# A change to a kernel

A Trainium2 kernel in raw Bass. Each change is traced through the code before it is run; then its result is given, and at the end why.

## The inputs

The reference program's inputs, by name, type and shape:

~~~text
L0_attn_x: float32 [32, 256, 128]
L0_attn_Wq: float32 [128, 128]
L0_attn_bq: float32 [128]
L0_attn_Wk: float32 [128, 128]
L0_attn_bk: float32 [128]
L0_attn_Wv: float32 [128, 128]
L0_attn_bv: float32 [128]
L0_attn_Wo: float32 [128, 128]
L0_attn_bo: float32 [128]
L0_attn_prior_lambda: float32 []
L0_ffn_gate_w: float32 [12, 128]
L0_ffn_expert_bias: float32 [12]
L0_ffn_w1: float32 [8, 256, 128]
L0_ffn_w2: float32 [8, 128, 256]
~~~

## The kernel

This version passes the check below. Parts that the changes do not touch are left out, as marked.

~~~python
from contextlib import ExitStack
import concourse.bass as bass
from concourse import mybir
F32 = mybir.dt.float32
F32R = mybir.dt.float32r
BF16 = mybir.dt.bfloat16
ALU = mybir.AluOpType
ACT = mybir.ActivationFunctionType
AX = mybir.AxisListType
P = 128
def wait(eng, sem, value):
    if not (isinstance(value, int) and value <= 0):
        eng.wait_ge(sem, value)
def alone(eng, waits_met):
    eng.sem_inc(waits_met, 1)
def bc(ap, axis, n):
    ap = ap.unsqueeze(axis)
    shape = list(ap.shape)
    shape[axis] = n
    return ap.broadcast_to(shape)
def build(nc, x, wq, bq, wk, bk, wv, bv, wo, bo, lam, gate, ebias, w1, w2, ident, prior, out, reach):
    N, D = x.shape
    E = gate.shape[1]
    FE = w1.shape[1] // 256
    L = prior.shape[0]
    H, HD = 16, 8
    TILES = N // P
    BT = 4
    BLK = BT * P
    NB = TILES // BT
    NBATCH = N // L
    SPARE = BT
    G, J = 4, 4
    KT = L // P
    QSCALE = float(HD) ** -0.5
    EPS = 1e-5
    LOWEST = -3.0e38
    HS = 4
    LAG = 2
    assert D == P and FE * 256 == w1.shape[1] and KT == 2 and G * J == H and E == 12
    with ExitStack() as ctx:
        def sb(name, shape, dt=F32):
            return ctx.enter_context(nc.sbuf_tensor(name, shape, dt))
        def sem(name):
            return ctx.enter_context(nc.semaphore(name))
# ... lines 46 to 115 left out
        a_xt_lo = sb("a_xt_lo", [P, L], BF16)
        q_op = sb("q_op", [P, 2, G, L], BF16)
        k_op = sb("k_op", [P, 2, G, L], BF16)
        q_sel = sb("q_sel", [P, 2, 2 * L], BF16)
        k_sel = sb("k_sel", [P, 2, 2 * L], BF16)
        v_op = sb("v_op", [P, 2, KT, H, 32])
# ... lines 122 to 131 left out
        banks = ctx.enter_context(nc.psum_tensor("banks", [P, 8, 512], F32))
# ... lines 133 to 141 left out
        def ffn_sems(k):
            names = ("stats_done var_ready rstd_ready rstd_step norm_step xn_ready xn_turned xtf_ready xt_step "
                     "xt_ready up_done h_ready lo_dve lo_pool down_done y_added gate_done "
                     "logits_read route_step gap_ready tanh_ready weight_step zero_step zero_added").split()
            return {n: sem(f"f{k}_{n}") for n in names}
        F = [ffn_sems(1), ffn_sems(2)]
        A = {n: sem(f"a_{n}") for n in (
            "stats_done var_ready rstd_ready rstd_step norm_step xn_ready xn_turned xt_hi_ready xt_ready "
            "k_done k_sel_ready k_ready q_done q_sel_ready q_ready v_done v_ready "
            "raw_done max_done max_step cols_ready cols_turned shift_ready "
            "st_done exp_done pv_done ot_ready ot_turned rden_step o_ready "
            "on_turned o_hi_ready o_ready2 proj_done biased x_added").split()}
        def tile_cols(t, n=1):
            return x_all[:, bass.ds(t * D, n * D)]
        block = ctx.enter_context(nc.Block())
        @block.sync
        def _(sp):
# ... lines 159 to 177 left out
            with sp.Fori(0, NB) as b:
                sp.wait_ge(F[1]["zero_added"], b + 1)
                sp.dma_start(out_tiles[:, bass.ds(b * BT, BT), :],
                             xv[:, bass.ds(b * BT, BT), :]).then_inc(out_stored, 16)
            sp.wait_ge(out_stored, 16 * NB)
        @block.tensor
        def _(pe):
            U, Y, TX, GL = (0, 1, 2, 3), (4, 5), 6, 7
            def ffn_look_ahead(S, b):
                wait(pe, S["xn_ready"], b + 1)
                wait(pe, S["xtf_ready"], b)
                for t in range(BT):
                    mm = pe.transpose(banks[:, TX, bass.ts(t, P)], xn[:, t, :], ident_f[:])
                mm.then_inc(S["xn_turned"], 1)
            def ffn_logits(S, b):
                wait(pe, S["xtf_ready"], b + 1)
                wait(pe, S["logits_read"], b)
                for t in range(BT):
                    mm = pe.matmul(banks[:, GL, bass.ts(t, E)], xt_f[:, bass.ts(t, P)], gate_t[:],
                                   start=True, stop=True)
                mm.then_inc(S["gate_done"], 1)
            def ffn_up(S, b, e, par):
                for half in range(2):
                    c = 2 * e + half
                    wait(pe, S["h_ready"], 2 * FE * b + c - 3)
                    o = banks[:, U[c % 4], :]
                    pe.matmul(o, w1_hi[:, c, :], xt_hi[:, par, :], start=True, stop=False)
                    pe.matmul(o, w1_hi[:, c, :], xt_lo[:, par, :], start=False, stop=False)
                    pe.matmul(o, w1_lo[:, c, :], xt_hi[:, par, :], start=False,
                              stop=True).then_inc(S["up_done"], 1)
            def ffn_down(S, b, e):
# ... lines 209 to 213 left out
                for t in range(BT):
                    o = banks[:, Y[e % 2], bass.ts(t, P)]
                    for half in range(2):
                        c = 2 * e + half
                        hi, lo = h_hi[:, e % HS, half, bass.ts(t, P)], h_lo[:, e % HS, half, bass.ts(t, P)]
                        pe.matmul(o, hi, w2_hi[:, c, :], start=half == 0, stop=False)
                        pe.matmul(o, hi, w2_lo[:, c, :], start=False, stop=False)
                        mm = pe.matmul(o, lo, w2_hi[:, c, :], start=False, stop=half == 1)
                mm.then_inc(S["down_done"], 1)
            def ffn_turn(S, b, par, before=True):
                wait(pe, S["xt_ready"], b + 1)
                for e in range(FE):
                    ffn_up(S, b, e, par)
                    if e == 5:
                        ffn_look_ahead(S, b + 1)
                    if e == LAG and not before:
                        pe.wait_ge(ffn_ready, 2)
                    if e >= LAG:
# ... lines 232 to 236 left out
            def ffn(S):
                ffn_look_ahead(S, 0)
                ffn_logits(S, 0)
                pe.wait_ge(ffn_ready, 1)
                ffn_turn(S, 0, 0, before=False)
                with pe.Fori(0, NB // 2 - 1) as i:
                    ffn_turn(S, 2 * i + 1, 1)
                    ffn_turn(S, 2 * i + 2, 0)
                ffn_turn(S, NB - 1, 1)
                for e in range(FE - LAG, FE):
                    ffn_down(S, NB - 1, e)
            pe.wait_ge(consts_in, 16)
            pe.wait_ge(gate_in, 32)
            ffn(F[0])
            ST, MX, PV, M = (0, 1), (2, 3), (4, 5), (6, 7)
            pe.wait_ge(attn_ready, 1)
            pe.wait_ge(attn_pool_ready, 1)
            pe.wait_ge(F[0]["y_added"], FE * NB)
            for which in range(2):
                for g in range(G):
                    mm = pe.matmul(banks[:, M[1], G * which + g:G * which + g + 1],
                                   bias_f[:, which, J * g:J * g + J, :].rearrange("p j c -> p (j c)"),
                                   ident_f[0:1, 0:1], start=True, stop=True)
            mm.then_inc(bias_turned, 1)
            pe.wait_ge(bias_ready, 1)
            def project(o, w_hi, w_lo, g2, done):
                for k in range(2):
                    g = 2 * g2 + k
                    cols = o[:, bass.ts(k, L)]
                    wh = w_hi[:, J * g:J * g + J, :].rearrange("p j c -> p (j c)")
                    wl = w_lo[:, J * g:J * g + J, :].rearrange("p j c -> p (j c)")
                    pe.matmul(cols, wh, a_xt_hi[:], start=True, stop=False)
                    pe.matmul(cols, wh, a_xt_lo[:], start=False, stop=False)
                    mm = pe.matmul(cols, wl, a_xt_hi[:], start=False, stop=True)
                mm.then_inc(done, 1)
            def raw_scores(b, par, v):
                gp, qt, j = v // 8, v % 8 // 4, v % 4
                wait(pe, A["q_ready"], 2 * b + gp + 1)
                wait(pe, A["k_ready"], 2 * b + gp + 1)
                wait(pe, A["max_done"], 16 * b + v - 1)
                for k in range(2):
                    r, g = 32 * j, 2 * gp + k
                    mm = pe.matmul(banks[:, MX[v % 2], bass.ts(k, L)],
                                   q_op[r:r + 32, par, g, bass.ts(qt, P)], k_op[r:r + 32, par, g, :],
                                   start=True, stop=True)
                mm.then_inc(A["raw_done"], 1)
            def scores(b, par, u):
                gp, kt, j = u // 8, u % 8 // 4, u % 4
                wait(pe, A["shift_ready"], 2 * b + gp + 1)
                wait(pe, A["exp_done"], 16 * b + u - 1)
                o = banks[:, ST[u % 2], :]
                o = banks[:, ST[u % 2], :].rearrange("p (k c) -> p k c", k=2)
                for k in range(2):
                    r, g = 32 * j, 2 * gp + k
                    pe.matmul(o[:, k, :], k_op[r:r + 32, par, g, bass.ts(kt, P)], q_op[r:r + 32, par, g, :],
                              start=k == 0, stop=True, skip_group_check=True)
                c0, c1 = max(0, kt * P - reach), min(L, kt * P + P + reach)
                pe.matmul(o[:, :, c0:c1], ident_r[:], bc(prior_hi[:, kt, c0:c1], 1, 2),
                          start=False, stop=True, skip_group_check=True)
                mm = pe.matmul(o[:, :, c0:c1], ident_r[:], bc(prior_lo[:, kt, c0:c1], 1, 2),
                               start=False, stop=True, skip_group_check=True)
                mm.then_inc(A["st_done"], 1)
            def weighted(b, par, w):
                gp, kt, k = w // 4, w % 4 // 2, w % 2
                wait(pe, A["exp_done"], 16 * b + 4 * (w // 2) + 4)
                if w == 0:
                    wait(pe, A["v_ready"], b + 1)
                    wait(pe, A["ot_ready"], 2 * b - 1)
                if w == 4:
                    wait(pe, A["ot_ready"], 2 * b)
                for j in range(J):
                    mm = pe.matmul(banks[32 * j:32 * j + 32, PV[gp], bass.ts(k, L)],
                                   v_op[:, par, kt, J * (2 * gp + k) + j, :],
                                   probs[:, w // 2 % 2, j, bass.ts(k, L)],
                                   start=kt == 0 and k == 0, stop=kt == 1, skip_group_check=True)
                mm.then_inc(A["pv_done"], 1)
            def turn_cols(b, par, gp):
                wait(pe, A["cols_ready"], 2 * b + gp + 1)
                o = banks[:, M[gp], :].bitcast(BF16)
                for k in range(2):
                    for qt in range(KT):
                        mm = pe.transpose(o[:, bass.ts(2 * k + qt, P)],
                                          max_cols[:, gp, k, qt].rearrange("p j c -> p (j c)"), ident_h[:])
                mm.then_inc(A["cols_turned"], 1)
            def turn_tokens(b):
                wait(pe, A["xn_ready"], b + 1)
                wait(pe, A["v_ready"], b)
                for t in range(KT):
                    mm = pe.transpose(banks[:, M[1], bass.ts(t, P)], a_xn[:, t, :], ident_f[:])
                mm.then_inc(A["xn_turned"], 1)
            def turn(b, par, ahead=True, main=True, behind=True):
                nxt = 1 - par
                for u in range(16):
                    if main:
                        scores(b, par, u)
                    if u < 5 and main:
                        raw_scores(b, par, 11 + u)
                    if u >= 5 and ahead:
                        raw_scores(b + 1, nxt, u - 5)
                    if u in (5, 6, 9, 10, 13, 14) and main:
                        weighted(b, par, 2 * ((u - 5) // 4) + (u - 5) % 4)
                    if u in (1, 2) and behind:
                        weighted(b - 1, nxt, 5 + u)
                    if u == 1 and ahead:
                        wait(pe, A["xt_ready"], b + 2)
                        project(banks[:, M[1], :], wk_hi, wk_lo, 0, A["k_done"])
                    if u == 2 and ahead:
                        wait(pe, A["shift_ready"], 2 * b + 1)
                        project(banks[:, M[0], :], wq_hi, wq_lo, 0, A["q_done"])
                    if u in (4, 5) and behind:
                        qt = u - 4
                        wait(pe, A["ot_ready"], 2 * b)
                        if qt == 0:
                            if ahead:
                                wait(pe, A["k_ready"], 2 * b + 3)
                            elif main:
                                wait(pe, A["xt_ready"], NBATCH + 1)
                            else:
                                wait(pe, A["shift_ready"], 2 * NBATCH)
                        if qt == 1:
                            if ahead:
                                wait(pe, A["q_ready"], 2 * b + 3)
                            elif main:
                                wait(pe, A["shift_ready"], 2 * b + 1)
                            else:
                                wait(pe, A["biased"], b - 1)
                        for g in range(G):
                            mm = pe.transpose(banks[:, M[1 - qt], bass.ts(g, P)],
                                              ot_sb[:, g, bass.ts(qt, P)], ident_f[:])
                        mm.then_inc(A["ot_turned"], 1)
                    if u == 6 and main:
                        if behind:
                            wait(pe, A["o_ready"], 2 * b - 1)
                        else:
                            wait(pe, A["k_ready"], 2 * b + 3)
                        turn_cols(b, par, 1)
                    if u == 8 and ahead:
                        if main:
                            wait(pe, A["shift_ready"], 2 * b + 2)
                        else:
                            wait(pe, A["k_ready"], 2 * b + 3)
                        project(banks[:, M[1], :], wk_hi, wk_lo, 1, A["k_done"])
                    if u == 9 and behind:
                        wait(pe, A["o_ready"], 2 * b)
                        for t in range(KT):
                            mm = pe.transpose(banks[:, M[0], bass.ts(t, P)], o_n[:, t, :], ident_f[:])
                        mm.then_inc(A["on_turned"], 1)
                    if u == 10 and ahead:
                        wait(pe, A["k_ready"], 2 * b + 4)
                        project(banks[:, M[1], :], wq_hi, wq_lo, 1, A["q_done"])
                    if u == 11 and behind:
                        wait(pe, A["o_ready2"], b)
                        for t in range(KT):
                            o = banks[:, M[0], bass.ts(t, P)]
                            pe.matmul(o, o_hi[:, bass.ts(t, P)], wo_hi[:], start=True, stop=False)
                            pe.matmul(o, o_hi[:, bass.ts(t, P)], wo_lo[:], start=False, stop=False)
                            mm = pe.matmul(o, o_lo[:, bass.ts(t, P)], wo_hi[:], start=False, stop=True)
                        mm.then_inc(A["proj_done"], 1)
                    if u == 12 and ahead:
                        wait(pe, A["q_ready"], 2 * b + 4)
                        for t in range(KT):
                            o = banks[:, M[1], bass.ts(t, P)]
                            pe.matmul(o, a_xt_hi[:, bass.ts(t, P)], wv_hi[:], start=True, stop=False)
                            pe.matmul(o, a_xt_hi[:, bass.ts(t, P)], wv_lo[:], start=False, stop=False)
                            mm = pe.matmul(o, a_xt_lo[:, bass.ts(t, P)], wv_hi[:], start=False, stop=True)
                        mm.then_inc(A["v_done"], 1)
                    if u == 14 and ahead:
                        if behind:
                            wait(pe, A["biased"], b)
                        else:
                            wait(pe, A["q_ready"], 2 * b + 3)
                        turn_cols(b + 1, nxt, 0)
                    if u == 15 and ahead:
                        turn_tokens(b + 2)
            turn_tokens(0)
            turn(-1, 1, main=False, behind=False)
            turn(0, 0, behind=False)
            turn(1, 1)
            turn(2, 0)
            with pe.Fori(1, NBATCH // 2 - 1) as i:
                turn(2 * i + 1, 1)
                turn(2 * i + 2, 0)
            turn(NBATCH - 1, 1, ahead=False)
            turn(NBATCH, 0, ahead=False, main=False)
            pe.wait_ge(attn_done, 1)
            ffn(F[1])
        @block.scalar
        def _(act):
            U, TX = (0, 1, 2, 3), 6
            def ffn_xt(S, b):
                wait(act, S["xn_turned"], b + 1)
                wait(act, S["gate_done"], b)
                wait(act, S["xt_ready"], b)
                act.activation(xt_f[:], banks[:, TX, :], ACT.Copy).then_inc(S["xtf_ready"], 1)
            def ffn_tanh(S, b):
                wait(act, S["gap_ready"], b + 1)
                wait(act, S["weight_step"], 5 * b)
                act.activation(tanh_gap[:], gap[:], ACT.Tanh, scale=0.5).then_inc(S["tanh_ready"], 1)
            def ffn_turn(S, b):
                for e in range(FE):
                    m = FE * b + e
                    if e == 1:
                        ffn_tanh(S, b)
                    for half in range(2):
                        c = 2 * e + half
                        wait(act, S["up_done"], 2 * FE * b + c + 1)
                        wait(act, S["lo_pool" if half == 0 else "lo_dve"], m + 1 - HS)
                        act.activation(h_f[:, e % HS, half, :], banks[:, U[c % 4], :], ACT.Silu)
                        wait(act, S["down_done"], m + 1 - HS)
                        act.activation(h_hi[:, e % HS, half, :], banks[:, U[c % 4], :],
                                       ACT.Silu).then_inc(S["h_ready"], 1)
                    if e == 5:
                        ffn_xt(S, b + 1)
            def ffn(S):
                ffn_xt(S, 0)
                ffn_turn(S, 0)
                with act.Fori(1, NB) as b:
                    ffn_turn(S, b)
            ffn(F[0])
            ST, PV, M = (0, 1), (4, 5), (6, 7)
            act.wait_ge(attn_ready, 1)
            act.wait_ge(bias_ready, 1)
            act.wait_ge(F[0]["y_added"], FE * NB)
            def high_tokens(b):
                wait(act, A["xn_turned"], b + 1)
                wait(act, A["v_done"], b)
                act.activation(a_xt_hi[:], banks[:, M[1], 0:L], ACT.Copy).then_inc(A["xt_hi_ready"], 1)
            def low_rows(sel, which, g2, bank):
                for k in range(2):
                    g = 2 * g2 + k
                    i = act.activation(sel[:, g2, bass.ts(k, L)], banks[:, bank, bass.ts(k, L)], ACT.Identity,
                                       bias=bias_sel[:, which, g:g + 1], scale=neg_lo[:, which:which + 1])
                return i
            def turn(b, par, ahead=True, main=True, behind=True):
                nxt = 1 - par
                for u in range(16):
                    if main:
                        q = u // 4
                        wait(act, A["st_done"], 16 * b + u + 1)
                        wait(act, A["pv_done"], 8 * b + 2 * q - 2)
                        act.activation(probs[:, q % 2, u % 4, :], banks[:, ST[u % 2], :],
                                       ACT.Exp).then_inc(A["exp_done"], 1)
                    if (u == 1 or u == 8) and ahead:
                        g2 = 0 if u == 1 else 1
                        n = 2 * (b + 1) + g2
                        wait(act, A["k_done"], n + 1)
                        wait(act, A["k_ready"], n - 1)
                        low_rows(k_sel, 1, g2, M[1]).then_inc(A["k_sel_ready"], 1)
                    if (u == 2 or u == 10) and ahead:
                        g2 = 0 if u == 2 else 1
                        n = 2 * (b + 1) + g2
                        wait(act, A["q_done"], n + 1)
                        wait(act, A["q_ready"], n - 1)
                        low_rows(q_sel, 0, g2, M[g2]).then_inc(A["q_sel_ready"], 1)
                    if u == 3 and behind:
                        wait(act, A["pv_done"], 8 * b)
                        wait(act, A["ot_turned"], 2 * b - 2)
                        act.activation(ot_sb[:, 2:4, :].rearrange("p g c -> p (g c)"),
                                       banks[:, PV[1], :], ACT.Copy).then_inc(A["ot_ready"], 1)
                    if u == 10 and behind:
                        wait(act, A["on_turned"], b)
                        wait(act, A["proj_done"], b - 1)
                        act.activation(o_hi[:], banks[:, M[0], 0:L], ACT.Copy).then_inc(A["o_hi_ready"], 1)
                    if u == 11 and main:
                        wait(act, A["pv_done"], 8 * b + 4)
                        wait(act, A["ot_turned"], 2 * b)
                        act.activation(ot_sb[:, 0:2, :].rearrange("p g c -> p (g c)"),
                                       banks[:, PV[0], :], ACT.Copy).then_inc(A["ot_ready"], 1)
                    if u == 15 and ahead:
                        high_tokens(b + 2)
            high_tokens(0)
            turn(-1, 1, main=False, behind=False)
            turn(0, 0, behind=False)
            turn(1, 1)
            turn(2, 0)
            with act.Fori(1, NBATCH // 2 - 1) as i:
                turn(2 * i + 1, 1)
                turn(2 * i + 2, 0)
            turn(NBATCH - 1, 1, ahead=False)
            turn(NBATCH, 0, ahead=False, main=False)
            act.wait_ge(attn_done, 1)
            ffn(F[1])
        @block.gpsimd
        def _(pool):
            pool.memset(x_all[:, TILES * D:], 0.0)
            pool.memset(neg_half[:], -0.5)
            pool.memset(bias_f[:], 0.0)
            pool.iota(rank[:], pattern=[[-1, E]], base=E, channel_multiplier=0,
                      allow_small_or_imprecise_dtypes=True).then_inc(pool_set, 1)
            pool.wait_ge(pool_set, 1)
            pool.memset(bias_f[:, 1, :, 3 * HD:3 * HD + 2], 1.0).then_inc(pool_set, 1)
            def attention_constants():
                n = [0]
                def done(ins):
                    n[0] += 1
                    ins.then_inc(pool_split, 1)
                    pool.wait_ge(pool_split, n[0])
                def split(hi, lo, src):
                    done(pool.tensor_copy(hi, src))
                    return pool.tensor_tensor(lo, src, hi, ALU.subtract)
                pool.memset(max_cols[:], 0.0)
                pool.memset(v_op[:], 0.0)
                pool.memset(wq_hi[:, :, 3 * HD:], 0.0)
                pool.memset(wq_lo[:, :, 3 * HD:], 0.0)
                pool.memset(wk_hi[:, :, 3 * HD:], 0.0)
                done(pool.memset(wk_lo[:, :, 3 * HD:], 0.0))
                pool.memset(v_op[:, :, :, :, HD:HD + 1], 1.0)
                pool.wait_ge(attn_in, 160)
                pool.wait_ge(dve_set, 3)
                for src, hi, lo in ((wq_s[:], wq_hi, wq_lo), (wstage[:, 1, :], wk_hi, wk_lo)):
                    s3 = src.rearrange("p (h d) -> p h d", d=HD)
                    for r in range(3):
                        split(hi[:, :, HD * r:HD * r + HD], lo[:, :, HD * r:HD * r + HD], s3)
                split(wv_hi[:], wv_lo[:], wstage[:, 2, :])
                split(wo_hi[:], wo_lo[:], wstage[:, 3, :]).then_inc(attn_pool_ready, 1)
            def root(S, b, n, ve, rs, mv):
                wait(pool, S["var_ready"], b + 1)
                alone(pool, waits_met)
                pool.tensor_scalar(ve[:], mv[:, :, 1], EPS, 1.0, ALU.add, ALU.mult).then_inc(S["rstd_step"], 1)
                wait(pool, S["rstd_step"], b + 1)
                wait(pool, S["xn_ready"], b)
                pool.tensor_tensor(rs[:], ve[:], neg_half[:, 0:n], ALU.pow).then_inc(S["rstd_ready"], 1)
            def norm_apply(S, b, tile0, n, mv, rs, dst):
                wait(pool, S["var_ready"], b + 1)
                wait(pool, S["xn_turned"], b)
                pool.tensor_tensor(dst[:], tile_cols(tile0, n).rearrange("p (t d) -> p t d", d=D),
                                   bc(mv[:, :, 0], 2, D), ALU.subtract).then_inc(S["norm_step"], 1)
                wait(pool, S["norm_step"], b + 1)
                wait(pool, S["rstd_ready"], b + 1)
                pool.tensor_tensor(dst[:], dst[:], bc(rs[:], 2, D), ALU.mult).then_inc(S["xn_ready"], 1)
            def ffn_norm(S, b):
                wait(pool, S["zero_step"], b)
                norm_apply(S, b, BT * b, BT, meanvar, rstd, xn)
            def zero_part(S, b):
                wait(pool, S["weight_step"], 5 * b + 5)
                wait(pool, S["xn_ready"], b + 1)
                wait(pool, S["zero_added"], b)
                pool.tensor_tensor(xz[:], xn[:], bc(w_zero[:], 2, D), ALU.mult).then_inc(S["zero_step"], 1)
            def zero_add(S, b):
                wait(pool, S["zero_step"], b + 1)
                wait(pool, S["y_added"], FE * (b + 1))
                xt = tile_cols(BT * b, BT)
                pool.tensor_tensor(xt, xt, xz[:].rearrange("p t d -> p (t d)"),
                                   ALU.add).then_inc(S["zero_added"], 1)
# ... lines 581 to 594 left out
            def ffn(S, constants=False):
                root(S, 0, BT, var_eps, rstd, meanvar)
                ffn_norm(S, 0)
                if constants:
                    attention_constants()
                ffn_turn(S, 0, before=False)
                with pool.Fori(1, NB) as b:
                    ffn_turn(S, b)
                zero_add(S, NB - 1)
            ffn(F[0], constants=True)
            def batch_norm(b):
                root(A, b, KT, a_var_eps, a_rstd, a_meanvar)
                norm_apply(A, b, KT * b, KT, a_meanvar, a_rstd, a_xn)
            batch_norm(0)
            with pool.Fori(1, NBATCH + 1) as b:
                batch_norm(b)
            pool.wait_ge(attn_done, 1)
            ffn(F[1])
        @block.vector
        def _(dve):
            Y, TX, GL = (4, 5), 6, 7
            def norm_stats(S, b, tile0, n, st, mv):
                wait(dve, S["stats_done"], b)
                for t in range(n):
                    i = dve.bn_stats(st[:, t, :], tile_cols(tile0 + t))
                i.then_inc(S["stats_done"], 1)
                wait(dve, S["stats_done"], b + 1)
                wait(dve, S["xn_ready"], b)
                alone(dve, waits_met)
                for t in range(n):
                    i = dve.bn_aggr(mv[:, t, :], st[:, t, :])
                i.then_inc(S["var_ready"], 1)
            def link(S, b, step, ins):
                ins.then_inc(S["route_step"], 1)
                wait(dve, S["route_step"], 11 * b + step)
# ... lines 630 to 643 left out
            def route_second(S, b):
                wait(dve, S["route_step"], 11 * b + 7)
                link(S, b, 8, dve.tensor_tensor(eq[:], masked[:], bc(top1[:], 2, E), ALU.is_equal))
                link(S, b, 9, dve.tensor_tensor(ranked[:], eq[:], bc(rank[:], 1, BT), ALU.mult))
                link(S, b, 10, dve.tensor_reduce(first[:], ranked[:], AX.X, ALU.max))
                dve.tensor_tensor(hot1[:], bc(rank[:], 1, BT), bc(first[:], 2, E),
                                  ALU.is_equal).then_inc(S["route_step"], 1)
            def xt_parts(S, b, nxt):
                wait(dve, S["xtf_ready"], b + 1)
                wait(dve, S["up_done"], 2 * FE * (b - 1))
                dve.tensor_copy(xt_hi[:, nxt, :], xt_f[:]).then_inc(S["xt_step"], 1)
                wait(dve, S["xt_step"], b + 1)
                dve.tensor_tensor(xt_lo[:, nxt, :], xt_f[:], xt_hi[:, nxt, :],
                                  ALU.subtract).then_inc(S["xt_ready"], 1)
            def route_weigh(S, b):
# ... lines 659 to 673 left out
            def add_expert(S, b, e):
                m = FE * b + e
                wait(dve, S["down_done"], m + 1)
                wait(dve, S["y_added"], m)
                for t in range(BT):
                    xt = tile_cols(BT * b + t)
                    i = dve.scalar_tensor_tensor(xt, banks[:, Y[e % 2], bass.ts(t, P)], w_tok[:, t, e:e + 1],
                                                 xt, ALU.mult, ALU.add)
                i.then_inc(S["y_added"], 1)
# ... lines 683 to 723 left out
            def done(ins):
                n[0] += 1
                ins.then_inc(dve_set, 1)
                dve.wait_ge(dve_set, n[0])
            def first_weights():
                dve.wait_ge(w1_in, 16)
                w1h = w1_hi[:].rearrange("p c f -> p (c f)")
                done(dve.tensor_copy(w1h, w1_f[:]))
                dve.tensor_tensor(w1_lo[:].rearrange("p c f -> p (c f)"), w1_f[:], w1h,
                                  ALU.subtract).then_inc(ffn_ready, 1)
            def second_weights():
                dve.wait_ge(w2_in, 16)
                w2h = w2_hi[:].rearrange("p c f -> p (c f)")
                done(dve.tensor_copy(w2h, w2_f[:]))
                dve.tensor_tensor(w2_lo[:].rearrange("p c f -> p (c f)"), w2_f[:], w2h,
                                  ALU.subtract).then_inc(ffn_ready, 1)
                dve.wait_ge(attn_in, 160)
                dve.tensor_scalar(wq_s[:], wstage[:, 0, :], QSCALE, None, ALU.mult).then_inc(dve_set, 1)
                n[0] += 1
            def attention_constants():
                for r in range(3):
                    dve.tensor_scalar(bias_f[:, 0, :, HD * r:HD * r + HD],
                                      bstage[:, 0, :].rearrange("p (h d) -> p h d", d=HD), QSCALE, None, ALU.mult)
                    dve.tensor_copy(bias_f[:, 1, :, HD * r:HD * r + HD],
                                    bstage[:, 1, :].rearrange("p (h d) -> p h d", d=HD))
                dve.tensor_copy(ident_h[:], ident_f[:])
                dve.tensor_copy(ident_r[:], ident_f[:])
                iv = ident_f[:].rearrange("p (j c) -> p j c", c=32)
                dve.tensor_reduce(neg_lo[:, 0:1], iv[:, :, HD:2 * HD], AX.XY, ALU.add, negate=True)
                dve.tensor_reduce(neg_lo[:, 1:2], iv[:, :, 2 * HD:3 * HD], AX.XY, ALU.add, negate=True)
                done(dve.tensor_scalar(prior_f[:], prior_f[:], lam_b[:, 0:1], None, ALU.mult))
                done(dve.tensor_copy(prior_hi[:], prior_f[:]))
                dve.tensor_tensor(prior_lo[:], prior_f[:], prior_hi[:].bitcast(F32),
                                  ALU.subtract).then_inc(attn_ready, 1)
            dve.wait_ge(x0_in, 16)
            dve.wait_ge(consts_in, 16)
            dve.wait_ge(gate_in, 32)
            dve.wait_ge(pool_set, 2)
            ffn(F[0], first=True)
            MX, M = (2, 3), (6, 7)
            def batch_stats(b):
                norm_stats(A, b, KT * b, KT, a_stats, a_meanvar)
            def low_tokens(b):
                wait(dve, A["xt_hi_ready"], b + 1)
                dve.tensor_tensor(a_xt_lo[:], banks[:, M[1], 0:L], a_xt_hi[:], ALU.subtract).then_inc(A["xt_ready"], 1)
            def maxima(b, v):
                gp, qt, j = v // 8, v % 8 // 4, v % 4
                wait(dve, A["raw_done"], 16 * b + v + 1)
                wait(dve, A["max_done"], 16 * b + v - 1)
                if v % 8 == 0:
                    wait(dve, A["cols_ready"], 2 * b + gp - 1)
                alone(dve, waits_met)
                for k in range(2):
                    i = dve.tensor_tensor_reduce(dump[:, 2 * (v % 2) + k, :], banks[:, MX[v % 2], bass.ts(k, L)],
                                                 prior_f[:, qt, :], 1.0, LOWEST, ALU.add, ALU.max,
                                                 row_max[:, gp, k, qt, j:j + 1])
                i.then_inc(A["max_done"], 1)
            def columns(b, gp):
                wait(dve, A["max_done"], 16 * b + 8 * gp + 8)
                wait(dve, A["cols_turned"], 2 * b + gp - 1)
                rm = row_max[:, gp].rearrange("p k t j -> p (k t) j")
                mc = max_cols[:, gp].rearrange("p k t j c -> p (k t) j c")
                hi, lo = mc[:, :, :, 3 * HD], mc[:, :, :, 3 * HD + 1]
                dve.tensor_scalar(hi, rm, -1.0, None, ALU.mult).then_inc(A["max_step"], 1)
                wait(dve, A["max_step"], 2 * b + gp + 1)
                dve.scalar_tensor_tensor(lo, rm, -1.0, hi, ALU.mult, ALU.subtract).then_inc(A["cols_ready"], 1)
            def merge(b, par, gp):
                wait(dve, A["cols_turned"], 2 * b + gp + 1)
                wait(dve, A["max_done"], 16 * b + 8 * gp + 8)
                q = q_op[:, par, 2 * gp:2 * gp + 2, :].rearrange("p g c -> p (g c)")
                dve.tensor_tensor(q, banks[:, M[gp], :].bitcast(BF16)[:, 0:2 * L], q,
                                  ALU.add).then_inc(A["shift_ready"], 1)
            def operand(kind, dst, sel, b, nxt, g2, bank):
                which = "qk".index(kind)
                wait(dve, A[kind + "_sel_ready"], 2 * (b + 1) + g2 + 1)
                for k in range(2):
                    g = 2 * g2 + k
                    i = dve.scalar_tensor_tensor(dst[:, nxt, g, :], banks[:, bank, bass.ts(k, L)],
                                                 bias_col[:, which, g:g + 1], sel[:, g2, bass.ts(k, L)],
                                                 ALU.add, ALU.add)
                i.then_inc(A[kind + "_ready"], 1)
            def turn(b, par, ahead=True, main=True, behind=True):
                nxt = 1 - par
                for u in range(16):
                    if u < 5 and main:
                        maxima(b, 11 + u)
                    if u >= 5 and ahead:
                        maxima(b + 1, u - 5)
                    if u == 2 and ahead:
                        operand("k", k_op, k_sel, b, nxt, 0, M[1])
                    if u == 3 and ahead:
                        operand("q", q_op, q_sel, b, nxt, 0, M[0])
                    if u == 4 and main:
                        columns(b, 1)
                    if u == 6 and main:
                        merge(b, par, 1)
                    if u in (5, 6) and behind:
                        qt = u - 5
                        wait(dve, A["ot_turned"], 2 * (b - 1) + qt + 1)
                        wait(dve, A["on_turned"], b - 1)
                        ov = banks[:, M[1 - qt], :].rearrange("p (h c) -> p h c", c=32)
                        dve.reciprocal(rden[:, qt, :], ov[:, :, HD]).then_inc(A["rden_step"], 1)
                        wait(dve, A["rden_step"], 2 * (b - 1) + qt + 1)
                        dve.tensor_tensor(o_n[:, qt, :].rearrange("p (h d) -> p h d", d=HD), ov[:, :, 0:HD],
                                          bc(rden[:, qt, :], 2, HD), ALU.mult).then_inc(A["o_ready"], 1)
                    if u == 8 and ahead:
                        batch_stats(b + 2)
                    if u == 9 and ahead:
                        operand("k", k_op, k_sel, b, nxt, 1, M[1])
                    if u == 10 and behind:
                        wait(dve, A["o_hi_ready"], b)
                        wait(dve, A["proj_done"], b - 1)
                        dve.tensor_tensor(o_lo[:], banks[:, M[0], 0:L], o_hi[:],
                                          ALU.subtract).then_inc(A["o_ready2"], 1)
                    if u == 11 and ahead:
                        operand("q", q_op, q_sel, b, nxt, 1, M[1])
                    if u == 12 and ahead:
                        columns(b + 1, 0)
                    if u == 12 and behind:
                        wait(dve, A["proj_done"], b)
                        wait(dve, A["x_added"], b - 1)
                        for t in range(KT):
                            i = dve.tensor_tensor(o_b[:, t, :], banks[:, M[0], bass.ts(t, P)], bo_b[:], ALU.add)
                        i.then_inc(A["biased"], 1)
                        wait(dve, A["biased"], b)
                        xt = tile_cols(KT * (b - 1), KT)
                        dve.tensor_tensor(xt, xt, o_b[:].rearrange("p t d -> p (t d)"),
                                          ALU.add).then_inc(A["x_added"], 1)
                    if u == 13 and ahead:
                        wait(dve, A["v_done"], b + 2)
                        for t in range(KT):
                            i = dve.tensor_tensor(v_op[:, nxt, t, :, 0:HD],
                                                  banks[:, M[1], bass.ts(t, P)].rearrange("p (h d) -> p h d", d=HD),
                                                  bv_b[:].rearrange("p (h d) -> p h d", d=HD), ALU.add)
                        i.then_inc(A["v_ready"], 1)
                    if u == 14 and ahead:
                        merge(b + 1, nxt, 0)
                    if u == 15 and ahead:
                        low_tokens(b + 2)
            dve.wait_ge(bias_turned, 1)
            done(dve.tensor_copy(bias_col[:].rearrange("p w g -> p (w g)"), banks[:, M[1], 0:2 * G]))
            dve.tensor_tensor(bias_sel[:], bias_col[:], bc(neg_lo[:], 2, G), ALU.mult).then_inc(bias_ready, 1)
            dve.wait_ge(F[0]["zero_added"], NB)
            batch_stats(0)
            low_tokens(0)
            turn(-1, 1, main=False, behind=False)
            turn(0, 0, behind=False)
            turn(1, 1)
            turn(2, 0)
            with dve.Fori(1, NBATCH // 2 - 1) as i:
                turn(2 * i + 1, 1)
                turn(2 * i + 2, 0)
            turn(NBATCH - 1, 1, ahead=False)
            turn(NBATCH, 0, ahead=False, main=False)
            dve.wait_ge(A["x_added"], NBATCH)
            dve.wait_ge(A["biased"], NBATCH)
            dve.memset(first[:], 0.0).then_inc(attn_done, 1)
            ffn(F[1])
def kernel(**inputs):
    import numpy as np
    import concourse.bacc as bacc
    from concourse.bass_utils import run_bass_kernel_spmd
    def f32(name):
        return np.asarray(inputs[name])
    x = f32("L0_attn_x")
    B, L, D = x.shape
    w1, w2 = f32("L0_ffn_w1"), f32("L0_ffn_w2")
    FE, F, _ = w1.shape
    pos = np.arange(L, dtype=np.float32)
    dist = np.abs(pos[:, None] - pos[None, :])
    prior = np.zeros_like(dist)
    for period, weight, sigma in ((1.0, 0.8, 0.5), (30.0, 0.4, 2.0)):
        prior = prior + np.float32(weight) * np.exp(-(dist - np.float32(period)) ** 2 / np.float32(2.0 * sigma ** 2))
    arrays = {
        "x": x.reshape(B * L, D),
        "wq": f32("L0_attn_Wq").T, "bq": f32("L0_attn_bq").reshape(1, D),
        "wk": f32("L0_attn_Wk").T, "bk": f32("L0_attn_bk").reshape(1, D),
        "wv": f32("L0_attn_Wv").T, "bv": f32("L0_attn_bv").reshape(1, D),
        "wo": f32("L0_attn_Wo").T, "bo": f32("L0_attn_bo").reshape(1, D),
        "lam": f32("L0_attn_prior_lambda").reshape(1, 1),
        "gate": f32("L0_ffn_gate_w").T,
        "ebias": f32("L0_ffn_expert_bias").reshape(1, -1),
        "w1": w1.transpose(2, 0, 1).reshape(D, FE * F),
        "w2": w2.transpose(0, 2, 1).reshape(FE * F // 128, 128, D).transpose(1, 0, 2).reshape(128, -1),
        "ident": np.eye(128, dtype=np.float32),
        "prior": prior.astype(np.float32),
    }
    arrays = {k: np.ascontiguousarray(v) for k, v in arrays.items()}
    nc = bacc.Bacc("TRN2", target_bir_lowering=False, num_devices=1)
    args = [nc.dram_tensor(f"in_{k}", v.shape, mybir.dt.from_np(v.dtype), kind="ExternalInput").ap()
            for k, v in arrays.items()]
    out = nc.dram_tensor("out", (B * L, D), F32, kind="ExternalOutput").ap()
    reach = int(dist[prior != 0].max())
    build(nc, *args, out, reach)
    r = run_bass_kernel_spmd(nc, [{f"in_{k}": v for k, v in arrays.items()}], core_ids=[0])
    return r.results[0]["out"].reshape(B, L, D)
~~~

## The check

Each version is built for the chip and then run in the instruction-level simulator with its race detector on. The run must end, and the outputs must be finite and agree with the reference within bounds. A version can fail by a data race, a semaphore race, a deadlock, NaN or inf, wrong values, a read of memory that it has not written, or a refusal by the build. The simulator fills memory that was never written with NaN and refuses most reads of bytes that still belong to an earlier tile.

## Change 1, to the kernel above

~~~diff
--- before.py
+++ after.py
@@ -320,7 +320,7 @@
                 mm.then_inc(A["cols_turned"], 1)
             def turn_tokens(b):
                 wait(pe, A["xn_ready"], b + 1)
-                wait(pe, A["v_ready"], b)
+                wait(pe, A["q_ready"], 2 * b)
                 for t in range(KT):
                     mm = pe.transpose(banks[:, M[1], bass.ts(t, P)], a_xn[:, t, :], ident_f[:])
                 mm.then_inc(A["xn_turned"], 1)
@@ -342,6 +342,7 @@
                         project(banks[:, M[1], :], wk_hi, wk_lo, 0, A["k_done"])
                     if u == 2 and ahead:
                         wait(pe, A["shift_ready"], 2 * b + 1)
+                        wait(pe, A["v_ready"], b + 1)
                         project(banks[:, M[0], :], wq_hi, wq_lo, 0, A["q_done"])
                     if u in (4, 5) and behind:
                         qt = u - 4
@@ -358,6 +359,7 @@
                                 wait(pe, A["q_ready"], 2 * b + 3)
                             elif main:
                                 wait(pe, A["shift_ready"], 2 * b + 1)
+                                wait(pe, A["v_ready"], NBATCH)
                             else:
                                 wait(pe, A["biased"], b - 1)
                         for g in range(G):
@@ -376,12 +378,12 @@
                         else:
                             wait(pe, A["k_ready"], 2 * b + 3)
                         project(banks[:, M[1], :], wk_hi, wk_lo, 1, A["k_done"])
-                    if u == 9 and behind:
+                    if u == 8 and behind:
                         wait(pe, A["o_ready"], 2 * b)
                         for t in range(KT):
                             mm = pe.transpose(banks[:, M[0], bass.ts(t, P)], o_n[:, t, :], ident_f[:])
                         mm.then_inc(A["on_turned"], 1)
-                    if u == 10 and ahead:
+                    if u == 11 and ahead:
                         wait(pe, A["k_ready"], 2 * b + 4)
                         project(banks[:, M[1], :], wq_hi, wq_lo, 1, A["q_done"])
                     if u == 11 and behind:
@@ -392,10 +394,11 @@
                             pe.matmul(o, o_hi[:, bass.ts(t, P)], wo_lo[:], start=False, stop=False)
                             mm = pe.matmul(o, o_lo[:, bass.ts(t, P)], wo_hi[:], start=False, stop=True)
                         mm.then_inc(A["proj_done"], 1)
-                    if u == 12 and ahead:
-                        wait(pe, A["q_ready"], 2 * b + 4)
+                    if u == 13 and ahead:
+                        if not behind:
+                            wait(pe, A["q_ready"], 2 * b + 3)
                         for t in range(KT):
-                            o = banks[:, M[1], bass.ts(t, P)]
+                            o = banks[:, M[0], bass.ds(L + t * P, P)]
                             pe.matmul(o, a_xt_hi[:, bass.ts(t, P)], wv_hi[:], start=True, stop=False)
                             pe.matmul(o, a_xt_hi[:, bass.ts(t, P)], wv_lo[:], start=False, stop=False)
                             mm = pe.matmul(o, a_xt_lo[:, bass.ts(t, P)], wv_hi[:], start=False, stop=True)
@@ -482,7 +485,7 @@
                         wait(act, A["k_done"], n + 1)
                         wait(act, A["k_ready"], n - 1)
                         low_rows(k_sel, 1, g2, M[1]).then_inc(A["k_sel_ready"], 1)
-                    if (u == 2 or u == 10) and ahead:
+                    if (u == 2 or u == 11) and ahead:
                         g2 = 0 if u == 2 else 1
                         n = 2 * (b + 1) + g2
                         wait(act, A["q_done"], n + 1)
@@ -493,7 +496,7 @@
                         wait(act, A["ot_turned"], 2 * b - 2)
                         act.activation(ot_sb[:, 2:4, :].rearrange("p g c -> p (g c)"),
                                        banks[:, PV[1], :], ACT.Copy).then_inc(A["ot_ready"], 1)
-                    if u == 10 and behind:
+                    if u == 9 and behind:
                         wait(act, A["on_turned"], b)
                         wait(act, A["proj_done"], b - 1)
                         act.activation(o_hi[:], banks[:, M[0], 0:L], ACT.Copy).then_inc(A["o_hi_ready"], 1)
@@ -830,13 +833,11 @@
                         batch_stats(b + 2)
                     if u == 9 and ahead:
                         operand("k", k_op, k_sel, b, nxt, 1, M[1])
-                    if u == 10 and behind:
+                    if u == 9 and behind:
                         wait(dve, A["o_hi_ready"], b)
                         wait(dve, A["proj_done"], b - 1)
                         dve.tensor_tensor(o_lo[:], banks[:, M[0], 0:L], o_hi[:],
                                           ALU.subtract).then_inc(A["o_ready2"], 1)
-                    if u == 11 and ahead:
-                        operand("q", q_op, q_sel, b, nxt, 1, M[1])
                     if u == 12 and ahead:
                         columns(b + 1, 0)
                     if u == 12 and behind:
@@ -849,14 +850,15 @@
                         xt = tile_cols(KT * (b - 1), KT)
                         dve.tensor_tensor(xt, xt, o_b[:].rearrange("p t d -> p (t d)"),
                                           ALU.add).then_inc(A["x_added"], 1)
-                    if u == 13 and ahead:
+                    if u == 12 and ahead:
+                        operand("q", q_op, q_sel, b, nxt, 1, M[1])
+                    if u == 14 and ahead:
                         wait(dve, A["v_done"], b + 2)
                         for t in range(KT):
                             i = dve.tensor_tensor(v_op[:, nxt, t, :, 0:HD],
-                                                  banks[:, M[1], bass.ts(t, P)].rearrange("p (h d) -> p h d", d=HD),
+                                                  banks[:, M[0], bass.ds(L + t * P, P)].rearrange("p (h d) -> p h d", d=HD),
                                                   bv_b[:].rearrange("p (h d) -> p h d", d=HD), ALU.add)
                         i.then_inc(A["v_ready"], 1)
-                    if u == 14 and ahead:
                         merge(b + 1, nxt, 0)
                     if u == 15 and ahead:
                         low_tokens(b + 2)
~~~

### Trace

**Step 1. Hunks in order.**
- `turn_tokens` (PE): the bank 7 transposes now wait `q_ready` 2b instead of `v_ready` b.
- PE u=2: adds a `v_ready` b+1 wait before the q projection of groups 0 and 1 into bank 6.
- PE u=5, main without ahead: adds a `v_ready` NBATCH wait before the `ot_sb` transposes into bank 6.
- PE: the `o_n` transposes into bank 6 move from u=9 to u=8; the second q projection (bank 7) moves from u=10 to u=11.
- PE: the V projection moves from u=12 to u=13 and from bank 7 columns 0..255 to bank 6 columns 256..511. Its `q_ready` 2b+4 wait goes; `q_ready` 2b+3 is kept only when not behind.
- ACT: the second `q_sel` moves from u=10 to u=11; `o_hi` moves from u=10 to u=9.
- DVE: `o_lo` moves to u=9; the second q operand moves to u=12, after the bias add; the V evacuation moves to u=14, reads bank 6 columns 256..511 and stands before `merge`.

**Step 2. Is bank 7 free for `turn_tokens(b+2)`?**
The call waits `q_ready` 2(b+2) = 2b+4. Turn b's second operand covers n = 2(b+1)+1, so it brings the count to 2b+4. At b=-1 the value is 2, reached in turn -1. At the last ahead turn, NBATCH-2, it is 2·NBATCH, the total. That operand is the last reader of bank 7 now that V has left it, and ACT's `q_sel` read precedes it through `q_sel_ready`. The bank is free. `high_tokens(b+2)` still waits `v_done` b+2 before it overwrites `a_xt_hi`, and `low_tokens` follows it through `xt_hi_ready`, so V's inputs hold.

**Step 3. Bank 6 at the next turn.**
Turn b evacuates V for batch b+1 and takes `v_ready` to b+2, so turn b+1's wait at u=2 for (b+1)+1 matches. At b=-1 the value is 0 and the wait is skipped, correctly. Turn NBATCH-1 has no u=2 projection; the u=5 wait for `v_ready` NBATCH equals the total. Both entries into bank 6 are covered.

**Step 4. Do the moved blocks deadlock?**
For a middle turn, b=3:
- PE u=8 waits `o_ready` 6, produced at DVE u=6.
- ACT u=9 waits `on_turned` 3, given at PE u=8; DVE u=9 then waits `o_hi_ready` 3.
- PE u=11 waits `k_ready` 10 (DVE u=9) and `o_ready2` 3 (DVE u=9).
- ACT u=11 waits `q_done` 10 from PE u=11.
- DVE u=12 waits `proj_done` 3, then `q_sel_ready` 10, both fed by u=11 work.
- PE u=13 starts `raw_scores(b+1, nxt, 8)`, which needs `q_ready` 2·4+1+1 = 10, from DVE u=12. DVE's maxima at u=12 need only v=7, issued at PE u=12.

Every wait points to earlier work, so no cycle appears. Turn -1 has the same ahead chain without the behind links. In the last turn only behind blocks run: `o_n` at u=8, `o_hi` and `o_lo` at u=9, projection at u=11.

**Step 5. Does V at PE u=13 meet the bias read in bank 6?**
With behind true, the V block has no wait of its own, while DVE's `o_b` add reads `banks[:, M[0], bass.ts(t, P)]`. But `raw_scores(b+1, nxt, 8)` stands earlier in PE's u=13 and waits `q_ready` 2b+4. DVE increments that after `wait(dve, A["biased"], b)`. So the bias read has finished before V writes. In turns -1 and 0 the same raw-scores wait also covers the first q evacuation. Closed by `wait(pe, A["q_ready"], 2 * b + gp + 1)`.

**Step 6. Columns and accumulation bits in bank 6.**
`turn_cols(b+1, nxt, 0)` writes BF16 columns 0..511 through the bitcast, which are fp32 columns 0..255. V uses 256..511. Bytes are disjoint. The transposes clear the bank's written bits, but both V groups are complete on the in-order PE by then, and no later matmul adds to them. Data values are kept. V's own `start=True` clears bits of groups already closed.

**Step 7. Does `turn_cols` at PE u=14 meet the V read on DVE?**
The question is bank ownership, not bytes. PE's u=14 waits, for b=3, are:
- `scores(3, 14)`: `shift_ready` 8, `exp_done` 16·3+13 = 61.
- `raw_scores(4, nxt, 9)`: `q_ready` 10, `k_ready` 10, `max_done` 16·4+8 = 72, which is maxima v=7 at DVE u=12.
- `weighted(3, par, 5)`: `exp_done` 16·3+12 = 60.
- `turn_cols`: `biased` 3, and `cols_ready` 9, which comes from `columns(4, 0)` at DVE u=12.

None is `v_ready`, and none is incremented after the V evacuation. On the DVE side, u=14 runs `maxima(4, 9)`, waiting `raw_done` 74 from PE's own u=14, then waits `v_done` 5 and reads `banks[:, M[0], bass.ds(L + t * P, P)]`. It waits `cols_turned` only later, in `merge`.

So PE's four transposes write bank 6 in all quadrants while DVE may be reading all quadrants of bank 6. Nothing orders them either way. Timing does not separate them: DVE reaches the read shortly after `raw_done` 74, and PE after that matmul pair has only four `weighted` matmuls before the transposes.

The Trainium skill's PSUM page says a TensorE write and a VectorE read on the same bank and quadrant collide even at disjoint columns, and that guarding must be by bank and quadrant. Before the change V sat in bank 7, and `turn_cols` in bank 6 waited `biased` b, so the two never shared a bank. The pair is new in every ahead turn; in turn -1 only `q_ready` 1 replaces `biased`.

**Step 8. Remaining places.**
`v_op[nxt]` is rewritten at DVE u=14; its last old readers are `weighted(b-1, nxt, 6..7)` at PE u=1 and 2, finished before `proj_done` b, which DVE has waited. `o_hi` is rewritten at ACT u=9 under `proj_done` b-1, and `o_lo` likewise. The new V read is an fp32 PSUM read by DVE, with one PSUM tensor, so it is legal. The omitted ffn lines are not touched.

**Step 9. Weighing.**
Counts, values and progress hold. One fault stands: the bank 6 transposes of `turn_cols` and the DVE V read have no order between them. Bytes are disjoint, so a detector that looked only at bytes would let it through; that is the main doubt. The forecast is a race report as a PSUM bank conflict, first in turn -1.

Verdict before the run: it fails with a data race (chance of passing: 30 in 100).

### Result

The version failed with a data race.

~~~text
PsumBankConflict: PSUM bank conflict (core 0): DVE READ(banks) and the earlier PE WRITE(banks) both use PSUM bank 6, partitions 0-31, and nothing orders them: the earlier instruction is PE instruction #4040 and engine DVE is only synchronized with PE instructions through #4036.
Prior Instruction I-1601 :  PE Matmult out=[dt.bfloat16@banks_set+6528:[[8192, 128], [1, 128]]] in=[dt.bfloat16@ident_h_set:[[128, 128], [1, 128]], dt.bfloat16@max_cols_set+384:[[1024, 128], [1, 128]]] start_tensor_calc=True stop_tensor_calc=True is_transpose=True tile_size=(128, 128) tile_position=(0, 0)  update:S[a_cols_turned]++1
Current Instruction I-7270 : DVE TensorTensor wait:S[a_v_done]>=1 out=[dt.float32@v_op_set:[[2048, 128], [32, 16], [1, 8]]] in=[dt.float32@banks_set+3328:[[4096, 128], [1, 128]], dt.float32@bv_b_set:[[128, 128], [1, 128]]] op=AluOpType.add 
~~~

## Trying a fix

Step 7 found this. PE I-1601, #4040, is a `turn_cols` transpose into `banks`; DVE I-7270 is the V read in bank 6, columns 256..383, waiting only `a_v_done` 1. DVE is synchronized through PE #4036. The repair makes PE wait for `v_ready` b+2 before those transposes.

~~~diff
--- before.py
+++ after.py
@@ -409,4 +409,5 @@
                         else:
                             wait(pe, A["q_ready"], 2 * b + 3)
+                        wait(pe, A["v_ready"], b + 2)
                         turn_cols(b + 1, nxt, 0)
                     if u == 15 and ahead:
~~~

DVE brings `v_ready` to b+2 before `merge` waits `cols_turned`, and it needs only `raw_done` and `v_done`, both issued earlier by PE. So the new wait orders both V reads before the transposes and closes no cycle; turn -1 waits for 1, the first increment. The u=2 and u=5 waits stay valid. The remaining risk is a second conflict hidden behind the first in the moved bank 6 or bank 7 work, though a recount of those entries found none. Chance of passing: 91 in 100.

The patched version passed the check.

The run confirms that the added `v_ready` wait orders the V reads before the transposes and leaves progress intact; the patched version was not run on a chip. It cures the fault and keeps the change, giving up the chance that these transposes, and the PE work behind them, run beside the V read. "it needs only `raw_done` and `v_done`" is false: `maxima` also waits `max_done`, which DVE's own earlier work supplies.

## Why change 1 failed

The deciding rule is in the Trainium skill's PSUM page: a TensorE write and a VectorE read are kept apart by bank and quadrant, disjoint columns included. Before the change V sat in bank 7, where the `v_ready` wait in `turn_tokens` protected its read. By that page an overlap on a chip gives `PSUM_COLLISION`, status 1004, and mostly wrong read data.

The trace in hindsight. The forecast was right, and step 7 decided it. Its counts for b=3 recompute correctly. In turn -1, which it names, no `weighted` matmuls stand between; its four belong to a middle turn.

One slip is in step 1: "`q_ready` 2b+3 is kept only when not behind". The old V block waited only 2b+4; the 2b+3 wait is new in it.

Step 9's doubt, about a detector "that looked only at bytes", is settled: the checker compares bank and partitions. The trace named no second fault, and the patched version showed none. The timing remark in step 7 was a guess that the verdict did not need.

To carry over. When a change moves a matmul result to another PSUM bank, list every access to that bank in the same quadrants, those of the moved result included, and for each pair made by two different engines find the wait that orders it, even at disjoint columns. Check the writer that comes after the result's evacuation as well as the readers before it.
